# A change to a kernel

A Trainium2 kernel in raw Bass. Each change is traced through the code before it is run; then its result is given, and at the end why.

## The inputs

From the reference program:

~~~python
kernel_name = 'mk_seq_preln_d1_jaxref_r4_a7e169'
~~~

The reference program's inputs, by name, type and shape:

~~~text
L0_attn_x: float32 [4, 512, 512]
L0_attn_w_qkv: float32 [512, 1536]
L0_attn_w_out: float32 [512, 512]
L0_attn_ln_scale: float32 [32]
L0_attn_ln_bias: float32 [32]
L0_ffn_gate_weight: float32 [16, 512]
L0_ffn_expert_bias: float32 [16]
L0_ffn_gate_proj: float32 [16, 256, 512]
L0_ffn_up_proj: float32 [16, 256, 512]
L0_ffn_down_proj: float32 [16, 512, 256]
L0_ffn_shared_gate: float32 [256, 512]
L0_ffn_shared_up: float32 [256, 512]
L0_ffn_shared_down: float32 [512, 256]
~~~

## The kernel

This version passes the check below. Parts that the changes do not touch are left out, as marked.

~~~python
from contextlib import ExitStack
import numpy as np
import concourse.bass as bass
from concourse import mybir
F32 = mybir.dt.float32
F16 = mybir.dt.float16
I32 = mybir.dt.int32
ALU = mybir.AluOpType
ACT = mybir.ActivationFunctionType
AX_X = mybir.AxisListType.X
P = 128
B, N, E = 4, 512, 512
H, D = 16, 32
HG = P // D
NG = H // HG
T = B * N
MB = N // P
EC = E // P
NX, TOPK, NGR, GTOP = 16, 4, 4, 2
GSZ = NX // NGR
FF = 256
FC = FF // P
ROUTE_SCALE = 2.5
EPS = 1e-5
TB = T // P
RT = T * TOPK // P + NX
NT = TB + RT
WC = 32
XW = E + WC
XS, WS = 1024.0, 256.0
QS = 64.0
HMAX = 4096.0
NC6 = EC + FC
HC = NC6 // 2
PIECE = HC * E // 2
JB = T // P
NCOL = NX * JB
CH = NCOL // P
NEG = 1.0e30
class Tile:
    def __init__(self, r, lo):
        self.r, self.lo, self.par = r, lo, lo % 2
    def at(self, d=0):
        return self.lo + d if self.r is None else self.r * 2 + (self.lo + d)
    def plus(self, d):
        return Tile(self.r, self.lo + d)
    def uses(self, d=0):
        return self.lo // 2 + 1 + d if self.r is None else self.r + (self.lo // 2 + 1 + d)
    def is_(self, n):
        return self.r is None and self.lo == n
    def below(self, n):
        return self.r is None and self.lo < n
    def shared(self):
        return self.lo < TB
def tile_pairs(eng, lo, hi, step):
    with eng.Fori(0, (hi - lo) // 2) as r:
        step(Tile(r, lo))
        step(Tile(r, lo + 1))
def constants():
# ... lines 60 to 72 left out
    c["tie16"] = np.tile((e[None, :] < e[:, None]).reshape(1, NX * NX), (P, 1))
    g = np.arange(NGR)
    c["tie4"] = np.tile((g[None, :] < g[:, None]).reshape(1, NGR * NGR), (P, 1))
    c["iota"] = np.tile(np.arange(NCOL)[None, :], (P, 1))
# ... lines 77 to 83 left out
def build(nc, x, w_qkv, w_out, ln_scale, ln_bias, gate_w, expert_bias, w_experts, cst, out):
    ctx = ExitStack()
    with ctx:
        sb = lambda n, s, d=F32: ctx.enter_context(nc.sbuf_tensor(n, s, d))
        sem = lambda n: ctx.enter_context(nc.semaphore(n))
        x1_dram = nc.dram_tensor("x1_scratch", [TB, P, E], F32, kind="Internal").ap()
        xn_dram = nc.dram_tensor("xn_scratch", [T + P, XW], I32, kind="Internal").ap()
        w16_dram = nc.dram_tensor("w16_scratch", [(NX + 1) * P, 2, NC6, E], F16, kind="Internal").ap()
        EW = EC * 2 * FF
        arena = sb("arena", [P, (NX + 1) * EW])
        EARLY = 5
        SPLIT = 3
        stage = arena[:, EARLY * EW:EARLY * EW + 2 * HC * E].rearrange("p (j n) -> p j n", j=2)
        halves = arena[:, EARLY * EW + 2 * HC * E:EARLY * EW + 4 * HC * E].bitcast(F16).rearrange(
            "p (j h n) -> p j h n", j=2, h=2)
        top = [(EARLY + SPLIT) * EW]
        def over(shape):
            n = int(np.prod(shape))
            a = arena[:, top[0]:top[0] + n]
            top[0] += n
            assert top[0] <= (NX + 1) * EW
            return a.rearrange("p (a b) -> p a b", a=shape[0]) if len(shape) == 2 else a
        gu = arena[:].bitcast(F16).rearrange("p (e h c n) -> p e h c n", e=NX + 1, h=2, c=EC)
        low = lambda at, n: arena[:, at * EW:at * EW + n]
        split16 = lambda a: a.bitcast(F16).rearrange("p g (h n) -> p h g n", h=2)
        wqkv = low(0, EC * 3 * E).rearrange("p (a b) -> p a b", a=EC)
        attT = [low(3, NG * N).rearrange("p (a b) -> p a b", a=NG), over([NG, N])]
        q16 = [split16(a) for a in attT]
        k16 = [split16(low(4, NG * N).rearrange("p (a b) -> p a b", a=NG)), split16(over([NG, N]))]
        wout = over([EC, E])
        xnT = over([EC, N])
# ... lines 115 to 120 left out
        C = {k: sb("c_" + k, [P, v.shape[1]]) for k, v in cst.items()}
# ... lines 122 to 139 left out
        sa = lambda n, s, d=F32: att.enter_context(nc.sbuf_tensor(n, s, d))
# ... lines 141 to 168 left out
        sm = lambda n, s, d=F32: moe.enter_context(nc.sbuf_tensor(n, s, d))
# ... lines 170 to 183 left out
        bank = [ctx.enter_context(nc.psum_tensor(f"bank{i}", [P, 512], F32)) for i in range(8)]
        quad = lambda bk: bk[:].rearrange("p (c n) -> p c n", c=4)
        oct16 = lambda bk: bk[:].bitcast(F16).rearrange("p (c n) -> p c n", c=8)
        consts_in, wqkv_in, wout_in, experts_in = map(sem, ("consts_in", "wqkv_in", "wout_in", "experts_in"))
        stage_in = [sem("stage_in0"), sem("stage_in1")]
        halves_out = [sem("halves_out0"), sem("halves_out1")]
        hi_done, lo_done, xhi_done, xn16_ready, up_used = map(sem, (
            "hi_done", "lo_done", "xhi_done", "xn16_ready", "up_used"))
        xin_in, xres_in, x1_out, xn2_out = map(sem, ("xin_in", "xres_in", "x1_out", "xn2_out"))
        memset_done = sem("memset_done")
        var1, std1, xn_ready = sem("var1"), sem("std1"), sem("xn_ready")
        xT_ps, xT_sb, q_ps, k_ps, v_ps = map(sem, ("xT_ps", "xT_sb", "q_ps", "k_ps", "v_ps"))
        q_roped, k_roped, centred, squares, hvar, hstd, qkn_ready = map(sem, (
            "q_roped", "k_roped", "centred", "squares", "hvar", "hstd", "qkn_ready"))
        v_sb, qkT_ps, qkT_sb = sem("v_sb"), sem("qkT_ps"), sem("qkT_sb")
        qk_lo, high_written, norm_known, logits_sb = map(sem, ("qk_lo", "high_written", "norm_known", "logits_sb"))
        p4_done = [sem("p4_done_even"), sem("p4_done_odd")]
        scores_ps, sq_done, p4_masked, pv_done, att_done = map(sem, (
            "scores_ps", "sq_done", "p4_masked", "pv_done", "att_done"))
        proj_ps, x1_ready, var2, std2, xn2_ready = map(sem, ("proj_ps", "x1_ready", "var2", "std2", "xn2_ready"))
        x2T_ps, x2T_sb, logits_ps, scores_sig, sel_ready, pos_ps, ab_ready, tab_ps = map(sem, (
            "x2T_ps", "x2T_sb", "logits_ps", "scores_sig", "sel_ready", "pos_ps", "ab_ready", "tab_ps"))
        xn2_lo, places_here, table_added = map(sem, ("xn2_lo", "places_here", "table_added"))
        count_ps, tiles_known, ids_ps, ids_ready = map(sem, (
            "count_ps", "tiles_known", "ids_ps", "ids_ready"))
        weights_ready, weights_out, zeros_out, weights_here = map(sem, (
            "weights_ready", "weights_out", "zeros_out", "weights_here"))
        numbers = sem("numbers")
        xg_in = [sem("xg_in0"), sem("xg_in1")]
        rows_in = [sem("rows_in0"), sem("rows_in1")]
        wd_in = [sem("wd_in0"), sem("wd_in1")]
        added = sem("added")
        gT_ps, gT_sb, gu_ps, silu_done, h_ready, hT_ps, hT_sb, y_ps, y_sb = map(sem, (
            "gT_ps", "gT_sb", "gu_ps", "silu_done", "h_ready", "hT_ps", "hT_sb", "y_ps", "y_sb"))
        x1r_in = [sem("x1r_in0"), sem("x1r_in1")]
        fin_out = [sem("fin_out0"), sem("fin_out1")]
        ident_in = sem("ident_in")
        NCST = len(cst) - 1 + 6
        upto = lambda b, m: b * MB + m + 1
        v_turn = lambda b, m: b * MB + ((3, 1, 2, 4)[m] if b else m + 1)
        bkA, bkB = bank[4], bank[5]
        block = ctx.enter_context(nc.Block())
        FIRST = 11
        def all_tiles(eng, step, routing):
            for t in range(FIRST):
                step(Tile(None, t))
                routing(t)
            tile_pairs(eng, FIRST, TB - 1, step)
            for t in range(TB - 1, TB + 3):
                step(Tile(None, t))
            tile_pairs(eng, TB + 3, NT - 1, step)
            step(Tile(None, NT - 1))
        @block.sync
        def _(sp):
            sp.dma_start(xin[:], x[0]).then_inc(xin_in, 16)
            sp.dma_start(C["ident"][:], cst["ident"]).then_inc(ident_in, 16)
            sp.dma_start(wqkv, w_qkv).then_inc(wqkv_in, 16)
            for k, v in cst.items():
                if k != "ident":
                    sp.dma_start(C[k][:], v).then_inc(consts_in, 16)
            for j in range(HG):
                if j < 2:
                    sp.dma_start(ln_s[64 * j:64 * j + 64, :], ln_scale[64 * j:64 * j + 64, :]).then_inc(consts_in, 16)
                else:
                    sp.dma_start(ln_b[64 * j - 128:64 * j - 64, :], ln_bias[64 * j - 128:64 * j - 64, :]).then_inc(consts_in, 16)
            sp.dma_start(gwT[:], gate_w).then_inc(consts_in, 16)
            sp.dma_start(ebias[:], expert_bias).then_inc(consts_in, 16)
            sp.dma_start(xres[:], x[0]).then_inc(xres_in, 16)
            sp.dma_start(wout, w_out).then_inc(wout_in, 16)
            sp.wait_ge(memset_done, 1)
            zeros = s_p4[:, 0, 0:2, :].rearrange("p j n -> p (j n)")
            sp.dma_start(xn_dram[T:T + P, :], zeros[:, 0:XW].bitcast(I32)).then_inc(weights_out, 16)
            sp.dma_start(out[T:T + P, :], zeros[:, 0:E]).then_inc(zeros_out, 16)
            def load_half(n):
                if n >= 2:
                    sp.wait_ge(lo_done, 2 * (n - 1))
                e, j = divmod(n, 2)
                sp.dma_start(stage[:, j], w_experts[e][:, j]).then_inc(stage_in[j], 16)
            def store_half(n):
                sp.wait_ge(lo_done, 2 * (n + 1))
                e, j = divmod(n, 2)
                sp.dma_start(w16_dram[e * P:e * P + P, :, HC * j:HC * j + HC, :].rearrange("p h c n -> p h (c n)"),
                             halves[:, j]).then_inc(halves_out[j], 16)
            def load_expert(e):
                sp.dma_start(gu[:, bass.ds(e, 1)].rearrange("p a h c n -> p (a h) (c n)"),
                             w16_dram[bass.ds(e * P, P), :, 0:EC, :].rearrange("p h c n -> p h (c n)")
                             ).then_inc(experts_in, 16)
            def store_weights(b):
                sp.wait_ge(weights_ready, b + 1)
                sp.dma_start(xn_dram[N * b:N * b + N, E:XW].rearrange("(m p) e -> p m e", p=P),
                             wrow[:].bitcast(I32)).then_inc(weights_out, 16)
            def load_rows(t):
                k = t.par
                if not t.below(2):
                    sp.wait_ge(gT_ps, t.at(-1))
                sp.dma_start(xg[:, k, 0:E], xn_dram[bass.ds(t.at() * P, P), 0:E]).then_inc(rows_in[k], 16)
            NH = 2 * (NX + 1)
            load_half(0)
            load_half(1)
            def halves_of(b, lo, hi):
                for n in range(2 * MB * b + lo, 2 * MB * b + hi):
                    store_half(n)
                    load_half(n + 2)
# ... lines 287 to 320 left out
            def load_residual(t):
                sp.dma_start(x1r[:, t.par], x1_dram[bass.ds(t.at(), 1)].rearrange("m p e -> p (m e)")
                             ).then_inc(x1r_in[t.par], 16)
            def store_result(t):
                sp.wait_ge(y_sb, t.at(1))
                sp.dma_start(out[bass.ds(t.at() * P, P), :], yy[:, t.par]).then_inc(fin_out[t.par], 16)
            def load_down(t):
                k = t.par
                if not t.below(2):
                    sp.wait_ge(y_ps, t.at(-1))
                e = 0 if t.shared() else sp.value_load(expert_id[0:1, bass.ds(t.at(-TB), 1)], min_val=0, max_val=NX)
                sp.dma_start(wd[:, k].rearrange("p h c n -> p h (c n)"),
                             w16_dram[bass.ds(e * P, P), :, EC:NC6, :].rearrange("p h c n -> p h (c n)")
                             ).then_inc(wd_in[k], 16)
            def shared_step(t):
                if t.r is not None or t.lo < TB - 2:
                    load_rows(t.plus(2))
                if not t.below(3):
                    store_result(t.plus(-3))
                    load_residual(t.plus(-1))
            def shared_and_expert(t):
                shared_step(t)
                load_expert(t.at(EARLY + SPLIT - 1))
# ... lines 344 to 351 left out
            APART = NX - EARLY - SPLIT
# ... lines 353 to 373 left out
        def _(pe):
            pe.wait_ge(ident_in, 16)
            def transposed_rows(b, src, ready, m, done, bk):
                pe.wait_ge(ready, upto(b, m))
                for c in range(EC):
                    mm = pe.transpose(quad(bk)[:, c], src[:, m, c * P:c * P + P], ident)
                mm.then_inc(done, 1)
            def first_T(b, m, bk):
                transposed_rows(b, xin, xn_ready, m, xT_ps, bk)
            def second_T(b, m, bk):
                transposed_rows(b, xn2[b], xn2_ready, m, x2T_ps, bk)
            def qkv(b, m, w, bk, done):
                pe.wait_ge(xT_sb, upto(b, m))
                for c in range(EC):
                    mm = pe.matmul(bk[:], xnT[:, c, m * P:m * P + P], wqkv[:, c, w * E:w * E + E],
                                   start=(c == 0), stop=(c == EC - 1))
                mm.then_inc(done, 1)
            def qk_transposes(b, m, bq, bk):
                pe.wait_ge(qkn_ready, upto(b, m))
                for w, to in enumerate((bq, bk)):
                    for g in range(NG):
                        mm = pe.transpose(quad(to)[:, g], qkn[:, w * E + g * P:w * E + g * P + P], ident)
                    mm.then_inc(qkT_ps, 1)
            def logits(b, m, bk):
                pe.wait_ge(x2T_sb, upto(b, m))
                for c in range(EC):
                    mm = pe.matmul(bk[:, m * NX:m * NX + NX], x2T[b][:, m, c, :], gwT[:, c, :],
                                   start=(c == 0), stop=(c == EC - 1))
                if m == MB - 1:
                    mm.then_inc(logits_ps, 1)
            def places(b, bk):
                pe.wait_ge(sel_ready, b + 1)
                for m in range(MB):
                    o = bk[:, m * NX:m * NX + NX]
                    pe.matmul(o, C["before"][:], sel[:, m, :], start=True, stop=False)
                    mm = pe.matmul(o, ones[:], seen[:, m, :], start=False, stop=True)
                mm.then_inc(pos_ps, 1)
            def table(b, bk):
                pe.wait_ge(ab_ready, b + 1)
                for h in range(CH):
                    for i in range(MB * TOPK):
                        mm = pe.matmul(bk[:, h * P:h * P + P], rb[:, i, h * P:h * P + P], ra[:, i, :],
                                       start=(i == 0), stop=(i == MB * TOPK - 1))
                mm.then_inc(tab_ps, 1)
# ... lines 418 to 431 left out
            def values(b, i):
                g, kb = divmod(i, MB)
                if kb == 0 and b + g:
                    pe.wait_ge(att_done, b * NG + g)
                for n in range(2):
                    for j in range(HG):
                        if n == 0:
                            pe.wait_ge(p4_masked, b * (NG * MB * HG) + (HG * i + j + 1))
                        r = slice(D * j, D * j + D)
                        w = vtok[b % 2][:, kb, (g * HG + j) * D:(g * HG + j) * D + D] if n == 0 else ones[:, 0:D]
# ... lines 442 to 444 left out
            def projection(b):
                pe.wait_ge(wout_in, 16)
                pe.wait_ge(sq_done, (b + 1) * (NG * MB * HG))
                for g in range(NG):
                    pe.wait_ge(att_done, b * NG + (g + 1))
                    for m in range(MB):
                        mm = pe.matmul(bank[m][:], attT[b % 2][:, g, m * P:m * P + P], wout[:, g, :],
                                       start=(g == 0), stop=(g == NG - 1))
                        if g == NG - 1:
                            mm.then_inc(proj_ps, 1)
# ... lines 455 to 607 left out
            def gather_T(t):
                k = t.par
                if t.shared():
                    pe.wait_ge(rows_in[k], t.uses() * 16)
                else:
                    pe.wait_ge(xg_in[k], t.plus(-TB).uses() * 16)
                if not t.below(2):
                    pe.wait_ge(gT_sb, t.at(-1))
                for c in range(2 * EC):
                    mm = pe.transpose(oct16(bank[k])[:, c], xg[:, k, 0:E].bitcast(F16)[:, c * P:c * P + P], ident16[:])
                mm.then_inc(gT_ps, 1)
            def gate_up(t, e, chunks):
                k = t.par
                for c in chunks:
                    for xh, wh in ((0, 0), (0, 1), (1, 0)):
                        w = gu[:, 0, wh, c, :] if e is None else gu[:, bass.ds(e, 1), wh, c, :]
                        mm = pe.matmul(bank[2 + k][:], xgT[:, k, xh * EC + c, :], w,
                                       start=(c == 0 and xh + wh == 0), stop=(c == EC - 1 and xh == 1))
                return mm
            def hidden_T(t):
                k = t.par
                pe.wait_ge(h_ready, t.at(1))
                if not t.below(1):
                    pe.wait_ge(hT_sb, t.at())
                for c in range(2 * FC):
                    mm = pe.transpose(oct16(bank[4])[:, c], h16[:, k, c // FC, (c % FC) * P:(c % FC) * P + P], ident16[:])
                mm.then_inc(hT_ps, 1)
            def down(t):
                k = t.par
                pe.wait_ge(hT_sb, t.at(1))
                pe.wait_ge(wd_in[k], 16 if t.shared() else t.plus(-TB).uses(1) * 16)
                if not t.below(2):
                    pe.wait_ge(y_sb, t.at(-1))
                for c in range(FC):
                    for hh_, wh in ((0, 0), (0, 1), (1, 0)):
                        mm = pe.matmul(bank[5 + k][:], hT[:, k, hh_ * FC + c, :], wd[:, k, wh, c, :],
                                       start=(c == 0 and hh_ + wh == 0), stop=(c == FC - 1 and hh_ == 1))
                mm.then_inc(y_ps, 1)
            def step(t):
# ... lines 647 to 650 left out
                pe.wait_ge(gT_sb, t.at(1))
                if not t.below(2):
                    pe.wait_ge(h_ready, t.at(-1))
                gate_up(t, e, range(EC - 1))
                if not t.is_(0):
                    hidden_T(t.plus(-1))
                gate_up(t, e, range(EC - 1, EC)).then_inc(gu_ps, 1)
                if not t.is_(NT - 1):
                    gather_T(t.plus(1))
                if not t.is_(0):
                    down(t.plus(-1))
            def routing(t):
# ... lines 663 to 667 left out
                    pe.wait_ge(sel_ready, B + 1)
                    pe.matmul(bank[7][:, 0:NX], ones[:], seen[:, 0, :], start=True, stop=True).then_inc(count_ps, 1)
                elif t == 10:
                    pe.wait_ge(tiles_known, 1)
                    for h in range(CH):
                        pe.matmul(bank[7][:, 0:RT], slot_tab[:, h, :], tile_hot[:, h, :], start=(h == 0), stop=(h == CH - 1))
                    for h in range(CH):
                        mm = pe.matmul(bank[7][:, RT:2 * RT], C["col_id"][:, h * P:h * P + P], tile_hot[:, h, :],
                                       start=(h == 0), stop=(h == CH - 1))
                    mm.then_inc(ids_ps, 1)
            pe.wait_ge(experts_in, 16 * EARLY)
            gather_T(Tile(None, 0))
            all_tiles(pe, step, routing)
            hidden_T(Tile(None, NT - 1))
            down(Tile(None, NT - 1))
        @block.scalar
        def _(act):
            act.wait_ge(memset_done, 1)
            def split_hi(j, q, n):
                a = slice(q * PIECE, q * PIECE + PIECE)
                act.activation(halves[:, j, 0, a], stage[:, j, a], ACT.Copy, scale=WS).then_inc(high_written, 1)
                act.wait_ge(high_written, n)
                act.activation(stage[:, j, a], stage[:, j, a], ACT.Copy, scale=WS).then_inc(hi_done, 1)
            def split_next(b, i):
                j, q = i // 2 % 2, i % 2
                if q == 0:
                    act.wait_ge(stage_in[j], b * (16 * MB) + 16 * (i // 4 + 1))
                    if i >= 4 or b:
                        act.wait_ge(halves_out[j], b * (16 * MB) + 16 * (i // 4))
                split_hi(j, q, b * (NG * MB) + (i + 1))
            def copy_rows(b, m, bk):
                act.wait_ge(x2T_ps, upto(b, m))
                if b < B - 1:
                    act.wait_ge(xn2_lo, upto(b, m))
                act.activation(x2T[b][:, m], quad(bk), ACT.Copy).then_inc(x2T_sb, 1)
            def copy_logits(b, bk):
                act.wait_ge(logits_ps, b + 1)
                act.activation(logit[:], bk[:, 0:MB * NX], ACT.Copy).then_inc(logits_sb, 1)
            def gate_scores(b):
                act.wait_ge(logits_sb, b + 1)
                act.activation(sc[:].rearrange("p m e -> p (m e)"), logit[:], ACT.Sigmoid).then_inc(scores_sig, 1)
            def qkT(b, m, bq, bk, ws=(0, 1)):
                for w in ws:
                    dst, ps = ((q16[b % 2], bq), (k16[b % 2], bk))[w]
                    act.wait_ge(qkT_ps, 2 * upto(b, m) - 1 + w)
                    act.activation(dst[:, 0, :, m * P:m * P + P], quad(ps), ACT.Identity,
                                   bias=ln_b[:, 0:1], scale=ln_s[:, 0:1])
                    if b + m:
                        act.wait_ge(qk_lo, 2 * upto(b, m) - 3 + w)
                    act.activation(qk32[:, w, :].rearrange("p (c n) -> p c n", c=4), quad(ps), ACT.Identity,
                                   bias=ln_b[:, 0:1], scale=ln_s[:, 0:1]).then_inc(qkT_sb, 1)
            def deviation(n):
                act.wait_ge(var1, n)
                act.activation(first[:, 0, :], mv[:, :, 1], ACT.Sqrt, bias=eps[:, 0:1]).then_inc(std1, 1)
            def first_norm(n, ms):
                act.wait_ge(norm_known, n)
                for m in ms:
                    act.activation(xin[:, m, :], xin[:, m, :], ACT.Identity, bias=first[:, 2, m:m + 1],
                                   scale=first[:, 1, m:m + 1]).then_inc(xn_ready, 1)
            def copy_first(b, m, bk):
                act.wait_ge(xT_ps, upto(b, m))
                act.activation(xnT[:, :, m * P:m * P + P], quad(bk), ACT.Copy).then_inc(xT_sb, 1)
            def copy_v(b, m, bk):
                act.wait_ge(v_ps, v_turn(b, m))
                if m == 1 and b >= 2:
                    act.wait_ge(xn2_out, 16 * (b - 1))
                act.activation(vtok[b % 2][:, m, :], bk[:], ACT.Copy).then_inc(v_sb, 1)
            def head_squares(b, m):
                act.wait_ge(centred, upto(b, m))
                act.activation(t2, t1, ACT.Square).then_inc(squares, 1)
            def head_deviation(b, m):
                act.wait_ge(hvar, upto(b, m))
                act.activation(hs[:, 1, :], hs[:, 0, :], ACT.Sqrt, bias=eps[:, 0:1], scale=1.0 / D).then_inc(hstd, 1)
            def row_deviation(b):
                act.wait_ge(var2, b + 1)
                act.activation(sd[:], mv[:, :, 1], ACT.Sqrt, bias=eps[:, 0:1]).then_inc(std2, 1)
            def rows_hi(b):
                for m in range(MB):
                    act.wait_ge(xn2_ready, upto(b, m))
                    act.activation(xn16[b % 2][:, m, 0, :], xn2[b][:, m, :], ACT.Copy, scale=XS).then_inc(xhi_done, 1)
            def fourth(b, i, j):
                act.wait_ge(sq_done, b * (NG * MB * HG) + (HG * i + j + 1))
                if i >= 2:
                    act.wait_ge(pv_done, b * (NG * MB) + (i - 1))
                w = N - P * (i % MB)
                act.activation(s_p4[:, i % 2, j, 0:w], s_sq[:, j, 0:w], ACT.Square).then_inc(p4_done[1], 1)
            def square(b, i, j):
                act.wait_ge(scores_ps, b * (NG * MB * HG) + (HG * i + j + 1))
                if i:
                    act.wait_ge(p4_done[j % 2], b * (NG * MB * 2) + (2 * i - 1 + j // 2))
                w = N - P * (i % MB)
                act.activation(s_sq[:, j, 0:w], bank[j][:, 0:w], ACT.Square, scale=1.0 / (QS * QS)).then_inc(sq_done, 1)
            def ahead(b, i):
                nb, pb, lb, m, p = b + 1, b - 1, b + 2, i // MB, i % MB
                if p == 0 and m:
                    qkT(nb, m - 1, bkA, bkB, (0,))
                elif p == 1:
                    if m:
                        copy_v(nb, m, bkA)
                    elif b:
                        copy_first(nb, 3, bkA)
                    if i == 5 and b:
                        copy_rows(pb, 1, bkB)
                    elif i == 9 and b:
                        copy_logits(pb, bkB)
                        gate_scores(pb)
                    elif i == 13 and lb < B:
                        copy_first(lb, 1, bkB)
                elif i == 10:
                    copy_v(nb, 0, bkB)
                elif i == 3 and b:
                    copy_rows(pb, 0, bkA)
                elif i == 6 and b:
                    copy_rows(pb, 2, bkB)
                elif i == 7 and b:
                    copy_rows(pb, 3, bkA)
                elif i == 11 and lb < B:
                    copy_first(lb, 0, bkA)
                elif i == 14 and lb < B:
                    copy_first(lb, 2, bkB)
            def last_ahead(b, i):
                pb = b - 1
                if i == 3:
                    copy_rows(pb, 0, bkA)
                    copy_rows(pb, 1, bkB)
                elif i == 4:
                    copy_rows(pb, 2, bkA)
                    copy_rows(pb, 3, bkB)
                elif i == 6:
                    copy_logits(pb, bkA)
                    gate_scores(pb)
            def sequence(b):
                nb, lb = b + 1, b + 2
                for i in range(NG * MB):
                    m, p = divmod(i, MB)
                    if nb < B:
# ... lines 804 to 858 left out
            def copy_hidden(t):
                k = t.par
                act.wait_ge(hT_ps, t.at(1))
                if not t.below(2):
                    act.wait_ge(y_ps, t.at(-1))
                act.activation(hT[:, k], oct16(bank[4])[:, 0:2 * FC], ACT.Copy).then_inc(hT_sb, 1)
            def copy_T(t):
                k = t.par
                act.wait_ge(gT_ps, t.at(1))
                if not t.below(2):
                    act.wait_ge(gu_ps, t.at(-1))
                act.activation(xgT[:, k], oct16(bank[k]), ACT.Copy).then_inc(gT_sb, 1)
            def step(t):
                k = t.par
                if not t.is_(0):
                    copy_hidden(t.plus(-1))
                act.wait_ge(gu_ps, t.at(1))
                if not t.below(2):
                    act.wait_ge(up_used, t.at(-1))
                act.activation(sg[:, k], bank[2 + k][:, 0:FF], ACT.Silu, scale=1.0 / (XS * WS)).then_inc(silu_done, 1)
                if not t.is_(NT - 1):
                    copy_T(t.plus(1))
            act.wait_ge(xn16_ready, B)
            copy_T(Tile(None, 0))
            all_tiles(act, step, lambda t: split_next(B, t) if t < 4 else None)
            copy_hidden(Tile(None, NT - 1))
        @block.gpsimd
        def _(pool):
            pool.memset(eps[:], EPS)
            pool.memset(ones[:], 1.0)
            pool.memset(seen[:, 0, :], 0.0)
            pool.memset(slot_tab[:], 0.0)
            pool.memset(wrow[:], 0.0)
            pool.memset(s_p4[:, 0, 0:2, :], 0.0)
            pool.drain()
            pool.memset(tile_hot[:], 0.0).then_inc(memset_done, 1)
            pool.wait_ge(consts_in, 16 * NCST)
            def sequence(b):
                for i in range(NG * MB):
                    for j in range(HG):
                        pool.wait_ge(p4_done[j % 2], b * (NG * MB * 2) + (2 * i + j // 2 + 1))
                        d = s_p4[:, i % 2, j, 0:P]
                        pool.tensor_tensor(d, d, C["causal"][:], ALU.mult).then_inc(p4_masked, 1)
                    split_lo(b, i)
            def split_lo(b, i):
                j, q = i // 2 % 2, i % 2
                a = slice(q * PIECE, q * PIECE + PIECE)
                pool.wait_ge(hi_done, b * (NG * MB) + (i + 1))
                pool.tensor_tensor(halves[:, j, 1, a], stage[:, j, a], halves[:, j, 0, a], ALU.subtract
                                   ).then_inc(lo_done, 1)
            for b in range(B):
                sequence(b)
            for i in range(4):
                split_lo(B, i)
            def weight(t):
                k = t.par
                pool.wait_ge(gT_ps, t.at(1))
                pool.wait_ge(h_ready, t.at(-1))
                e = pool.value_load(expert_id[0:1, bass.ds(t.at(-TB), 1)], min_val=0, max_val=NX)
                pool.tensor_copy(wr[:, k:k + 1], xg[:, k, E:XW].bitcast(F32)[:, bass.ds(e, 1)]
                                 ).then_inc(weights_here, 1)
            def gather_numbers(t, again=False):
                if not t.below(TB + 2):
                    pool.wait_ge(xg_in[t.par], t.plus(-TB).uses(0 if again else -1) * 16)
                pool.tensor_copy(gidx[:, t.par:t.par + 1], row_id[:, bass.ds(t.at(-TB), 1)]).then_inc(numbers, 1)
            def scatter_numbers(t):
                pool.tensor_copy(sidx[:, t.par:t.par + 1], row_id[:, bass.ds(t.at(-TB), 1)]).then_inc(numbers, 1)
            def gather(t):
                k = t.par
                pool.indirect_dma_start(out=xg[:, k], out_offset=None, in_=xn_dram,
                                        in_offset=bass.IndirectOffsetOnAxis(ap=gidx[:, k:k + 1], axis=0)
                                        ).then_inc(xg_in[k], 16)
            def scatter(t):
                k = t.par
                pool.indirect_dma_start(out=out, out_offset=bass.IndirectOffsetOnAxis(ap=sidx[:, k:k + 1], axis=0),
                                        in_=yy[:, k], in_offset=None, compute_op=ALU.add).then_inc(added, 16)
            def weight_and_rows(t):
                weight(t.plus(-2))
                pool.wait_ge(weights_here, t.at(-1 - TB))
                pool.wait_ge(numbers, t.at(-1 - TB) * 2 if not t.below(TB + 4) else t.at(2 - TB))
                if t.is_(NT - 1):
                    gather_numbers(t.plus(-1), again=True)
                else:
                    gather_numbers(t.plus(1))
                gather(t)
            def step(t):
                weight_and_rows(t)
                pool.wait_ge(y_sb, t.at(-3))
                pool.wait_ge(added, t.at(-4 - TB) * 16)
                scatter_numbers(t.plus(-3))
                scatter(t.plus(-4))
# ... lines 950 to 990 left out
        def _(dve):
            heads = lambda a: a.rearrange("p (h d) -> p h d", d=D)
            per_head = lambda a: a.unsqueeze(2).to_broadcast([P, 2 * H, D])
            def norm_stats(m, src, last):
                dve.bn_stats(st[:, m, :], src[:, m, :])
                if last is not None:
                    dve.drain()
                    for k in range(MB):
                        i = dve.bn_aggr(mv[:, k, :], st[:, k, :])
                    i.then_inc(last, 1)
            def normed(dst, src, ready):
                dve.reciprocal(sd[:], sd[:])
                dve.drain()
                for m in range(MB):
                    dve.tensor_scalar(dst[:, m, :], src[:, m, :], mv[:, m, 0:1], sd[:, m:m + 1],
                                      ALU.subtract, ALU.mult).then_inc(ready, 1)
            fl = lambda a: a.rearrange("p m e -> p (m e)")
            n1, n2 = MB * NGR, MB * NGR * 2
# ... lines 1009 to 1012 left out
            def compare(val, n):
                q = "p (m e f) -> p m e f"
                c1 = cmp1[:, 0:MB * n * n].rearrange(q, m=MB, e=n)
                c2 = cmp2[:, 0:MB * n * n].rearrange(q, m=MB, e=n)
                f = val.unsqueeze(2).to_broadcast([P, MB, n, n])
                e = val.unsqueeze(3).to_broadcast([P, MB, n, n])
                dve.tensor_tensor(c1, f, e, ALU.is_gt)
                dve.tensor_tensor(c2, f, e, ALU.is_equal)
                dve.drain()
            def ranks(dst, n, tie):
                q = "p (m e f) -> p m e f"
                c1 = cmp1[:, 0:MB * n * n].rearrange(q, m=MB, e=n)
                c2 = cmp2[:, 0:MB * n * n].rearrange(q, m=MB, e=n)
                dve.tensor_tensor(c2, c2, tie.rearrange("p (e f) -> p e f", e=n).unsqueeze(1).to_broadcast(
                    [P, MB, n, n]), ALU.mult)
                dve.drain()
                dve.tensor_tensor(c1, c1, c2, ALU.add)
                dve.drain()
                dve.tensor_reduce(dst, c1, AX_X, ALU.add)
                dve.drain()
# ... lines 1033 to 1051 left out
            def group_choice():
                gs = gp[:, 6, 0:n1].rearrange("p (m g) -> p m g", m=MB)
                compare(gs, NGR)
                ranks(gp[:, 7, 0:n1].rearrange("p (m g) -> p m g", m=MB), NGR, C["tie4"][:])
                dve.tensor_scalar(gp[:, 5, 0:n1], gp[:, 7, 0:n1], float(GTOP), None, ALU.is_lt)
                dve.drain()
                dve.tensor_scalar(gp[:, 4, 0:n1], gp[:, 5, 0:n1], NEG, -NEG, ALU.mult, ALU.add)
                dve.tensor_tensor(groups(mb[:]), groups(bi[:]), member(gp[:, 5, 0:n1]), ALU.mult)
                dve.drain()
                dve.tensor_tensor(groups(mb[:]), groups(mb[:]), member(gp[:, 4, 0:n1]), ALU.add)
                dve.drain()
            def expert_choice():
                ranks(rank[:], NX, C["tie16"][:])
                dve.tensor_scalar(sel[:], rank[:], float(TOPK), None, ALU.is_lt)
                dve.drain()
                for m in range(MB):
                    i = dve.tensor_tensor(seen[:, m + 1, :], seen[:, m, :], sel[:, m, :], ALU.add)
                    if m == MB - 1:
                        i.then_inc(sel_ready, 1)
                    dve.drain()
# ... lines 1072 to 1088 left out
            def chosen(dst, val, read=None):
                c1 = cmp1[:, 0:MB * TOPK * NX].rearrange("p (m k e) -> p m k e", m=MB, k=TOPK)
                i = dve.tensor_tensor(c1, oh, val, ALU.mult)
                if read is not None:
                    i.then_inc(read, 1)
                dve.drain()
                dve.tensor_reduce(dst, c1, AX_X, ALU.add)
                dve.drain()
            def choice_values():
                chosen(ek[:], C["iota"][:, 0:NX].unsqueeze(1).unsqueeze(1).to_broadcast([P, MB, TOPK, NX]))
# ... lines 1099 to 1114 left out
            def place_rows(m):
                for i in range(m * TOPK, m * TOPK + TOPK):
                    dve.tensor_scalar(ra[:, i, :], C["iota"][:, 0:P], kf[:, 0, i:i + 1], None, ALU.is_equal)
                    k = dve.tensor_scalar(rb[:, i, :], C["iota"][:], kf[:, 1, i:i + 1], tok4[:, i // TOPK:i // TOPK + 1],
                                          ALU.is_equal, ALU.mult)
                if m == MB - 1:
                    k.then_inc(ab_ready, 1)
            def add_table(b, bk):
                dve.wait_ge(tab_ps, b + 1)
                dve.tensor_tensor(slot_tab[:].rearrange("p h r -> p (h r)"), slot_tab[:].rearrange("p h r -> p (h r)"),
                                  bk[:, 0:NCOL], ALU.add).then_inc(table_added, 1)
            def first_norm_stats(n):
                dve.wait_ge(xin_in, n * 16)
                for m in range(MB):
                    norm_stats(m, xin, var1 if m == MB - 1 else None)
            def first_norm(n):
                dve.wait_ge(std1, n)
                dve.reciprocal(first[:, 1, :], first[:, 0, :])
                dve.drain()
                dve.scalar_tensor_tensor(out=first[:, 2, :], in0=mv[:, :, 0], scalar=-1.0, in1=first[:, 1, :],
                                         op0=ALU.mult, op1=ALU.mult).then_inc(norm_known, 1)
            def finish(b, g):
                blocks = lambda a: a.rearrange("p (c i) -> p c i", i=D)
                a = attT[b % 2][:, g, :]
                dve.wait_ge(pv_done, b * (NG * MB) + (g * MB + MB))
                dve.transpose(a, bank[7][:])
                dve.drain()
                dve.reciprocal(inv[:], blocks(a)[:, :, 0])
                dve.drain()
                dve.transpose(blocks(a), inv[:].unsqueeze(2).to_broadcast([P, N // D, D]))
                dve.drain()
                dve.tensor_tensor(a, bank[6][:], a, ALU.mult).then_inc(att_done, 1)
            def split_qk(b, m):
                for w, dst in enumerate((q16[b % 2], k16[b % 2])):
                    dve.wait_ge(qkT_sb, 2 * upto(b, m) - 1 + w)
                    dve.tensor_tensor(dst[:, 1, :, m * P:m * P + P], qk32[:, w, :].rearrange("p (c n) -> p c n", c=4),
                                      dst[:, 0, :, m * P:m * P + P], ALU.subtract).then_inc(qk_lo, 1)
            def rope(b, m, w, src, ready, done):
                dve.wait_ge(ready, upto(b, m))
                cos = C["rope_cos"][:, m * D:m * D + D].unsqueeze(1).to_broadcast([P, H, D])
                ps, a1, a2 = heads(src[:]), heads(t1[:, w * E:w * E + E]), heads(t2[:, w * E:w * E + E])
                dve.tensor_tensor(a1, ps, cos, ALU.mult)
                for h in range(2):
                    lo, hi = h * D // 2, (1 - h) * D // 2
                    sin = C["rope_sin"][:, m * D + lo:m * D + lo + D // 2].unsqueeze(1).to_broadcast([P, H, D // 2])
                    i = dve.tensor_tensor(a2[:, :, lo:lo + D // 2], ps[:, :, hi:hi + D // 2], sin, ALU.mult)
                i.then_inc(done, 1)
            def rope_q(b, m, src):
                dve.drain()
                rope(b, m, 0, src, q_ps, q_roped)
            def rope_k(b, m, src):
                rope(b, m, 1, src, k_ps, k_roped)
            def centre(b, m):
                dve.drain()
                dve.tensor_tensor(t1, t1, t2, ALU.add)
                dve.drain()
                dve.tensor_reduce(hs[:, 0, :], heads(t1), AX_X, ALU.add)
                dve.drain()
                dve.tensor_scalar(hs[:, 0, :], hs[:, 0, :], 1.0 / D, None, ALU.mult)
                dve.drain()
                dve.tensor_tensor(heads(t1), heads(t1), per_head(hs[:, 0, :]), ALU.subtract).then_inc(centred, 1)
            def head_variance(b, m):
                dve.wait_ge(squares, upto(b, m))
                dve.tensor_reduce(hs[:, 0, :], heads(t2), AX_X, ALU.add).then_inc(hvar, 1)
            def head_normed(b, m):
                dve.wait_ge(hstd, upto(b, m))
                dve.reciprocal(hs[:, 2, :], hs[:, 1, :])
                dve.drain()
                if b + m:
                    dve.wait_ge(qkT_ps, 2 * (b * MB + m))
                dve.tensor_tensor(heads(qkn[:]), heads(t1), per_head(hs[:, 2, :]), ALU.mult).then_inc(qkn_ready, 1)
            def fourths(b, i):
                kb = i % MB
                if i >= 2:
                    dve.wait_ge(pv_done, b * (NG * MB) + (i - 1))
                for j in (0, 2):
                    dve.wait_ge(sq_done, b * (NG * MB * HG) + (HG * i + j + 1))
                    s2 = s_sq[:, j, 0:N - P * kb]
                    dve.tensor_tensor(s_p4[:, i % 2, j, 0:N - P * kb], s2, s2, ALU.mult).then_inc(p4_done[0], 1)
            def rows_lo(b):
                for m in range(MB):
                    dve.wait_ge(xhi_done, upto(b, m))
                    i = dve.scalar_tensor_tensor(out=xn16[b % 2][:, m, 1, :], in0=xn2[b][:, m, :], scalar=XS,
                                                 in1=xn16[b % 2][:, m, 0, :], op0=ALU.mult, op1=ALU.subtract)
                    i.then_inc(xn2_lo, 1)
                dve.drain()
                dve.engine_nop().then_inc(xn16_ready, 1)
            def row_stats():
                for m in range(MB):
                    norm_stats(m, xres, var2 if m == MB - 1 else None)
            def row_normed(b):
                if b < B - 1:
                    dve.wait_ge(x1_out, 16 * (b + 1))
                dve.wait_ge(std2, b + 1)
                normed(xn2[b], xres, xn2_ready)
            def add_residual(b):
                dve.wait_ge(xres_in, b * 16 + 16)
                for m in range(MB):
                    dve.wait_ge(proj_ps, upto(b, m))
                    dve.tensor_tensor(xres[:, m, :], xres[:, m, :], bank[m][:], ALU.add).then_inc(x1_ready, 1)
                dve.drain()
            def ahead(b, i):
                nb, lb, m, p = b + 1, b + 2, i // MB, i % MB
                if p == 1 and m:
                    finish(b, m - 1)
                elif p == 2 and (m < MB - 1 or lb < B):
                    rope_q(nb if m < MB - 1 else lb, (m + 1) % MB, bkA)
                elif p == 3 and (m < MB - 1 or lb < B):
                    rope_k(nb if m < MB - 1 else lb, (m + 1) % MB, bkB)
            def behind(b, i):
                nb, pb, lb, m, p = b + 1, b - 1, b + 2, i // MB, i % MB
                if p == 0:
                    if m:
                        split_qk(nb, m - 1)
                    head_variance(nb, m)
                elif p == 1:
                    head_normed(nb, m)
                elif p == 3 and (m < MB - 1 or lb < B):
                    centre(nb if m < MB - 1 else lb, (m + 1) % MB)
                if i == 4 and lb < B:
                    first_norm_stats(lb + 1)
                if i == 6 and lb < B:
                    first_norm(lb + 1)
                if b == 0:
                    return
                if i == 0:
                    row_stats()
                elif i == 1:
                    row_normed(pb)
                elif i == 2:
                    if b >= 2:
                        add_table(b - 2, bkB)
                    rows_lo(pb)
                elif i == 9:
                    group_sums(pb)
                elif i == 10:
                    group_choice()
                    compare(mb[:], NX)
                elif i == 12:
                    expert_choice()
                elif i == 14:
                    choice_weights(pb)
                    choice_values()
                elif i == 15:
                    choice_places(pb, bkA)
            def last_behind(b, i):
                pb = b - 1
                if i == 0:
                    row_stats()
                elif i == 1:
                    add_table(pb - 1, bkB)
                    row_normed(pb)
                elif i == 2:
                    rows_lo(pb)
                elif i == 6:
                    group_sums(pb)
                elif i == 7:
                    group_choice()
                elif i == 8:
                    compare(mb[:], NX)
                elif i == 9:
                    expert_choice()
                elif i == 10:
                    choice_weights(pb)
                elif i == 11:
                    choice_values()
                    choice_places(pb, bkB)
                elif 12 <= i < 12 + MB:
                    place_rows(i - 12)
            def sequence(b):
                nb, lb = b + 1, b + 2
                for i in range(NG * MB):
                    if nb < B:
                        ahead(b, i)
                        fourths(b, i)
                        behind(b, i)
                    else:
                        if i % MB == 1 and i > 1:
                            finish(b, i // MB - 1)
                        fourths(b, i)
                        last_behind(b, i)
                if nb < B:
                    finish(b, NG - 1)
                    split_qk(nb, 3)
                    if b:
                        for m in range(MB):
                            place_rows(m)
                else:
                    finish(b, NG - 1)
                    add_table(b - 1, bkA)
                add_residual(b)
            first_norm_stats(1)
            first_norm(1)
            dve.wait_ge(consts_in, 16 * NCST)
            dve.wait_ge(memset_done, 1)
            dve.tensor_copy(ident16[:], C["ident16"][:])
            dve.tensor_scalar(ln_s[:], ln_s[:], QS, None, ALU.mult)
            dve.tensor_scalar(ln_b[:], ln_b[:], QS, None, ALU.mult)
            dve.wait_ge(weights_out, 16)
            dve.wait_ge(zeros_out, 16)
# ... lines 1315 to 1371 left out
            def find_rows():
                dve.wait_ge(ids_ps, 1)
                dve.tensor_scalar(free[:], bank[7][:, 0:RT], 0.0, C["free_row"][:, 0:1], ALU.is_equal, ALU.mult)
                dve.drain()
                dve.scalar_tensor_tensor(out=free[:], in0=bank[7][:, 0:RT], scalar=-1.0, in1=free[:],
                                         op0=ALU.add, op1=ALU.add)
                dve.tensor_copy(expert_id[:], bank[7][:, RT:2 * RT])
                dve.drain()
                dve.tensor_copy(row_id[:], free[:]).then_inc(ids_ready, 1)
# ... lines 1381 to 1401 left out
            def hidden(t):
# ... lines 1403 to 1423 left out
                dve.scalar_tensor_tensor(out=h16[:, k, 1], in0=h, scalar=hsc[:, k, 2:3], in1=h16[:, k, 0],
                                         op0=ALU.mult, op1=ALU.subtract).then_inc(h_ready, 1)
            def output(t):
                k = t.par
# ... lines 1428 to 1441 left out
            def step(t):
                hidden(t)
                if not t.is_(0):
                    output(t.plus(-1))
            all_tiles(dve, step, routing)
            output(Tile(None, NT - 1))
def kernel(**inputs):
# ... lines 1449 to 1458 left out
    arrays = {
# ... lines 1460 to 1462 left out
        "ln_scale": put(np.tile(a["attn_ln_scale"], HG)[:, None]),
        "ln_bias": put(np.tile(a["attn_ln_bias"], HG)[:, None]),
        "gate_w": put(a["ffn_gate_weight"].T.reshape(EC, P, NX).transpose(1, 0, 2)),
        "expert_bias": put(np.tile(a["ffn_expert_bias"][None, :], (P, 1))),
# ... lines 1467 to 1470 left out
    dram = lambda n, v: nc.dram_tensor(n, v.shape, F32, kind="ExternalInput").ap()
    aps = {k: dram(k, v) for k, v in arrays.items()}
    cst = {k: dram("const_" + k, v) for k, v in consts.items()}
    out = nc.dram_tensor("out", (T + P, E), F32, kind="ExternalOutput").ap()
# ... lines 1475 to 1479 left out
~~~

## The check

Each version is built for the chip and then run in the instruction-level simulator with its race detector on. The run must end, and the outputs must be finite and agree with the reference within bounds. A version can fail by a data race, a semaphore race, a deadlock, NaN or inf, wrong values, a read of memory that it has not written, or a refusal by the build. The simulator fills memory that was never written with NaN and refuses most reads of bytes that still belong to an earlier tile.

## Change 1, to the kernel above

~~~diff
--- before.py
+++ after.py
@@ -203,6 +203,7 @@
         proj_ps, x1_ready, var2, std2, xn2_ready = map(sem, ("proj_ps", "x1_ready", "var2", "std2", "xn2_ready"))
         x2T_ps, x2T_sb, logits_ps, scores_sig, sel_ready, pos_ps, ab_ready, tab_ps = map(sem, (
             "x2T_ps", "x2T_sb", "logits_ps", "scores_sig", "sel_ready", "pos_ps", "ab_ready", "tab_ps"))
+        lo_dve = sem("lo_dve")
         xn2_lo, places_here, table_added = map(sem, ("xn2_lo", "places_here", "table_added"))
         count_ps, tiles_known, ids_ps, ids_ready = map(sem, (
             "count_ps", "tiles_known", "ids_ps", "ids_ready"))
@@ -254,13 +255,19 @@
             zeros = s_p4[:, 0, 0:2, :].rearrange("p j n -> p (j n)")
             sp.dma_start(xn_dram[T:T + P, :], zeros[:, 0:XW].bitcast(I32)).then_inc(weights_out, 16)
             sp.dma_start(out[T:T + P, :], zeros[:, 0:E]).then_inc(zeros_out, 16)
+            def wait_lo(n):
+                b = n // (2 * MB)
+                if b in (0, B - 1):
+                    sp.wait_ge(lo_dve, 2 * (n % (2 * MB) + 1) + (NG * MB if b else 0))
+                else:
+                    sp.wait_ge(lo_done, 2 * (n + 1) - NG * MB * (1 if b < B else 2))
             def load_half(n):
                 if n >= 2:
-                    sp.wait_ge(lo_done, 2 * (n - 1))
+                    wait_lo(n - 2)
                 e, j = divmod(n, 2)
                 sp.dma_start(stage[:, j], w_experts[e][:, j]).then_inc(stage_in[j], 16)
             def store_half(n):
-                sp.wait_ge(lo_done, 2 * (n + 1))
+                wait_lo(n)
                 e, j = divmod(n, 2)
                 sp.dma_start(w16_dram[e * P:e * P + P, :, HC * j:HC * j + HC, :].rearrange("p h c n -> p h (c n)"),
                              halves[:, j]).then_inc(halves_out[j], 16)
@@ -683,8 +690,11 @@
         @block.scalar
         def _(act):
             act.wait_ge(memset_done, 1)
-            def split_hi(j, q, n):
+            def split_hi(j, q, n, once):
                 a = slice(q * PIECE, q * PIECE + PIECE)
+                if once:
+                    act.activation(halves[:, j, 0, a], stage[:, j, a], ACT.Copy, scale=WS).then_inc(hi_done, 1)
+                    return
                 act.activation(halves[:, j, 0, a], stage[:, j, a], ACT.Copy, scale=WS).then_inc(high_written, 1)
                 act.wait_ge(high_written, n)
                 act.activation(stage[:, j, a], stage[:, j, a], ACT.Copy, scale=WS).then_inc(hi_done, 1)
@@ -694,7 +704,7 @@
                     act.wait_ge(stage_in[j], b * (16 * MB) + 16 * (i // 4 + 1))
                     if i >= 4 or b:
                         act.wait_ge(halves_out[j], b * (16 * MB) + 16 * (i // 4))
-                split_hi(j, q, b * (NG * MB) + (i + 1))
+                split_hi(j, q, max(b - 1, 0) * (NG * MB) + (i + 1) if b < B else (B - 2) * (NG * MB) + (i + 1), b in (0, B - 1))
             def copy_rows(b, m, bk):
                 act.wait_ge(x2T_ps, upto(b, m))
                 if b < B - 1:
@@ -899,7 +909,8 @@
                         pool.wait_ge(p4_done[j % 2], b * (NG * MB * 2) + (2 * i + j // 2 + 1))
                         d = s_p4[:, i % 2, j, 0:P]
                         pool.tensor_tensor(d, d, C["causal"][:], ALU.mult).then_inc(p4_masked, 1)
-                    split_lo(b, i)
+                    if b not in (0, B - 1):
+                        split_lo(b, i)
             def split_lo(b, i):
                 j, q = i // 2 % 2, i % 2
                 a = slice(q * PIECE, q * PIECE + PIECE)
@@ -1199,6 +1210,12 @@
                     i.then_inc(xn2_lo, 1)
                 dve.drain()
                 dve.engine_nop().then_inc(xn16_ready, 1)
+            def split_lo(b, i):
+                j, q = i // 2 % 2, i % 2
+                a = slice(q * PIECE, q * PIECE + PIECE)
+                dve.wait_ge(hi_done, b * (NG * MB) + (i + 1))
+                dve.scalar_tensor_tensor(out=halves[:, j, 1, a], in0=stage[:, j, a], scalar=WS, in1=halves[:, j, 0, a],
+                                         op0=ALU.mult, op1=ALU.subtract).then_inc(lo_dve, 1)
             def row_stats():
                 for m in range(MB):
                     norm_stats(m, xres, var2 if m == MB - 1 else None)
@@ -1287,12 +1304,18 @@
                     if nb < B:
                         ahead(b, i)
                         fourths(b, i)
+                        if i and b == 0:
+                            split_lo(b, i - 1)
                         behind(b, i)
                     else:
                         if i % MB == 1 and i > 1:
                             finish(b, i // MB - 1)
                         fourths(b, i)
+                        if i:
+                            split_lo(b, i - 1)
                         last_behind(b, i)
+                if b in (0, B - 1):
+                    split_lo(b, NG * MB - 1)
                 if nb < B:
                     finish(b, NG - 1)
                     split_qk(nb, 3)
~~~

### Trace

**Step 1. The hunks.**
- Semaphores: `lo_dve` is added.
- sync: `wait_lo(n)` chooses `lo_dve` or `lo_done` by `b = n // 8`. `load_half` and `store_half` call it.
- scalar: `split_hi(j, q, n, once)`. With `once` there is one activation, stage to `halves[:, j, 0, a]`, incrementing `hi_done`. The in-place scaling of `stage` and its `high_written` are skipped.
- scalar: `split_next` passes a new `high_written` count and `b in (0, B - 1)`.
- gpsimd: `split_lo(b, i)` is skipped for b = 0 and 3.
- vector: a new `split_lo` writes `halves[:, j, 1, a]` and increments `lo_dve`.
- vector `sequence`: it calls `split_lo(b, i - 1)` after `fourths`, and piece 15 after the loop.

**Step 2. Do the `wait_lo` counts match the increments?** There are 34 halves, two pieces each: 16 pieces per b for b = 0..3, then 4 for b = 4.
- n=0: `lo_dve` 2. n=7: 16. Vector makes 16 in b=0.
- n=8: b=1, `lo_done` 18-16 = 2. n=15: 16. n=16: 34-16 = 18. n=23: 32. Pool makes 32 over b=1,2.
- n=24: `lo_dve` 2+16 = 18. n=31: 32, the vector total.
- n=32: b=4, 66-32 = 34. n=33: 36. Pool's last `split_lo(B, i)` brings 33 to 36.

`load_half(n)` used 2(n-1), which equals 2((n-2)+1), so `wait_lo(n - 2)` keeps the meaning. Every count is reachable and exact.

**Step 3. Is `high_written` right?** It rises only for b = 1, 2, 4. For b=1 the argument is max(0,0)*16+i+1, so 1..16. For b=2 it is 17..32. For b=4 it is 2*16+i+1 = 33..36. Each equals the number issued so far, so the in-place rewrite of `stage` still follows its own read. `hi_done` rises once per piece in both branches, so b*16+i+1 holds for Pool and Vector alike.

**Step 4. Can a single semaphore be raised by two engines?** `hi_done` is raised by scalar only, `lo_dve` by vector only, `lo_done` by gpsimd only. No wait can be met by a foreign increment.

**Step 5. Is `stage` safe in the one-pass form?** Load n arrives through `stage_in[j]`. Scalar waits for it at q=0 and reads. Vector waits `hi_done`, which follows that wait, then reads. The next load into slot j is `load_half(n + 2)`, after `wait_lo(n)`, which needs both vector pieces, each of which needed scalar's activation. Both readers are therefore finished. For n=10 (b=1), `wait_lo(8)` asks `lo_done` 2, the two Pool pieces of half 8. At the seam, `load_half(8)` uses `wait_lo(6)`, `lo_dve` 14, which are pieces 12 and 13 of half 6. The right reader is named.

**Step 6. Is `halves` safe across the change of engine?** Piece (1,0) is written low by Pool into slot 0, last written by Vector for half 6. The chain is `lo_dve` 14, `store_half(6)`, `halves_out[0]` at 64, then scalar's `act.wait_ge(halves_out[j], 64 + 0)`, `hi_done` 17, Pool. Piece (1,2) goes the same way by half 7 and slot 1. Pool to Vector at b=3 closes with 192 in the same manner, and b=4 with 256: half 30 asks `lo_dve` 30, and half 31 asks 32. The DMA semaphores reach full multiples of 16 per store.

**Step 7. Values and legality.** The old low part was f16(256·w − hi), with 256·w stored first. The new one is `(stage * WS) - hi` in one instruction; 256 is a power of two, so the product is exact in fp32 and the result is the same. The operands are an fp32 tensor, an immediate, and an fp16 tensor, with fp16 out in SBUF, the form `rows_lo` already uses with its `scalar=XS`. All start at partition 0, so the two-input quadrant hang of the Trainium skill's VectorE page does not arise.

**Step 8. Do the neighbours on Vector lose an order?** The new instruction touches only `stage` and `halves`. `behind` starts `centre` with its own drain, and `head_variance` and `head_normed` wait on scalar semaphores. Nothing in Vector reads `halves` afterwards, so no same-engine read after write appears.

**Step 9. Can Vector's new wait deadlock?** At iteration i Vector waits for scalar piece i-1. Scalar's `sequence` is left out, so the place of `split_next` is unseen. Under the natural place, inside iteration i-1, the piece needs `stage_in` and `halves_out` only.
- b=0, i=1: piece 0 needs load 0 alone.
- i=5: piece 4 needs half 0 stored and half 2 loaded, i.e. `lo_dve` 2, made at Vector iteration 2.
- i=7: piece 6 needs half 1, `lo_dve` 4, made at iteration 4.
- i=15: piece 14 needs half 5, `lo_dve` 12, made at iteration 12.

There are always about three iterations of slack. Piece 15 is waited for after `behind(b, 15)`, so a scalar `head_squares` that waits for `centred` from there is served first.

**Step 10. Can the sync queue close a cycle?** Sync serves its waits in order, and lines 287 to 320 are left out. In b=0 the vector wait fed by sync inside the loop is `xin_in` 48 at `behind(0, 4)`. `split_lo(0, 3)` stands before it, so halves 0 and 1 can be stored without it; half 2 needed `fourths(0, 5)` in the old code too, which is already past it. In b=3, `row_normed(2)` waits `x1_out` 48 at i=1, while half 24 completes only at i=2. That would hang only if sync stored half 24 before x1 of batch 2, whose data exist since `add_residual(2)`. The weights of batch 2 come at i=10, when Vector needs piece 9 and so halves up to 26 stored, finished at i=6. A queue in time order satisfies this, but the printed lines do not show it.

**Step 11. Does some other wait still use the old `lo_done` total?** Among the printed lines, only the two replaced ones waited for it. Loads over the stage area by `load_expert` come at tile steps; their guard is left out. A wait of 68 there would hang, but none is visible.

**Step 12. Weighing.** Counts, buffers, values and operands all close. The riskiest new access is Vector's read of `stage[:, j, a]` against the next load, closed by `wait_lo(n - 2)` in `load_half`. What remains is a possible cycle through the unseen order of the sync and scalar queues, which nothing printed supports. The forecast is that the version passes, with a hang as the second possibility.

Verdict before the run: it passes the check (chance of passing: 83 in 100).

### Result

The version passed the check. It also gave the right result on a Trainium2 chip.

## Why change 1 passed

A near version failed with a semaphore race:

~~~text
SemaphoreRace: DVE (I-8624) increments semaphore 109:lo_done from 48 to 49 and is not ordered after SP (I-196)'s wait for it >= 48, which can be met by Pool (I-6886) (incremented it to 48) and also by this update: on hardware the wait may pass after either.
~~~

From that version to this one:

~~~diff
--- before.py
+++ after.py
@@ -204,4 +204,5 @@
         x2T_ps, x2T_sb, logits_ps, scores_sig, sel_ready, pos_ps, ab_ready, tab_ps = map(sem, (
             "x2T_ps", "x2T_sb", "logits_ps", "scores_sig", "sel_ready", "pos_ps", "ab_ready", "tab_ps"))
+        lo_dve = sem("lo_dve")
         xn2_lo, places_here, table_added = map(sem, ("xn2_lo", "places_here", "table_added"))
         count_ps, tiles_known, ids_ps, ids_ready = map(sem, (
@@ -255,11 +256,17 @@
             sp.dma_start(xn_dram[T:T + P, :], zeros[:, 0:XW].bitcast(I32)).then_inc(weights_out, 16)
             sp.dma_start(out[T:T + P, :], zeros[:, 0:E]).then_inc(zeros_out, 16)
+            def wait_lo(n):
+                b = n // (2 * MB)
+                if b in (0, B - 1):
+                    sp.wait_ge(lo_dve, 2 * (n % (2 * MB) + 1) + (NG * MB if b else 0))
+                else:
+                    sp.wait_ge(lo_done, 2 * (n + 1) - NG * MB * (1 if b < B else 2))
             def load_half(n):
                 if n >= 2:
-                    sp.wait_ge(lo_done, 2 * (n - 1))
+                    wait_lo(n - 2)
                 e, j = divmod(n, 2)
                 sp.dma_start(stage[:, j], w_experts[e][:, j]).then_inc(stage_in[j], 16)
             def store_half(n):
-                sp.wait_ge(lo_done, 2 * (n + 1))
+                wait_lo(n)
                 e, j = divmod(n, 2)
                 sp.dma_start(w16_dram[e * P:e * P + P, :, HC * j:HC * j + HC, :].rearrange("p h c n -> p h (c n)"),
@@ -1209,5 +1216,5 @@
                 dve.wait_ge(hi_done, b * (NG * MB) + (i + 1))
                 dve.scalar_tensor_tensor(out=halves[:, j, 1, a], in0=stage[:, j, a], scalar=WS, in1=halves[:, j, 0, a],
-                                         op0=ALU.mult, op1=ALU.subtract).then_inc(lo_done, 1)
+                                         op0=ALU.mult, op1=ALU.subtract).then_inc(lo_dve, 1)
             def row_stats():
                 for m in range(MB):
~~~

The place where it could most easily have broken is the change of engine for the low pieces: Vector makes batches 0 and 3, Pool makes batches 1, 2 and the last four pieces. The line that keeps it right is `.then_inc(lo_dve, 1)`, with `wait_lo` choosing the semaphore by `n // (2 * MB)`. `lo_done` is then raised by Pool alone and `lo_dve` by Vector alone, each in its queue's order, and each wait names one maker's count.

The near version kept one count. Vector made 16, Pool took it to 48, and Vector's `split_lo(3, 0)` made 49. SP's wait for 48 belongs to half 23: `store_half(23)` or `load_half(25)`; the message does not say which. Piece (3, 0) lies in slot 0, so its `hi_done` chain needs `halves_out[0]` at 192, which covers half 22. Nothing orders it after a wait for half 23 in slot 1, or after Pool's increment to 48 that this wait counts. Vector's increment could thus stand in for Pool's last one, and SP could store or overwrite half 23 too early. That harm on a chip is possible, not run.

The rule comes from the message: an increment by another engine that can also meet a wait must be ordered after that wait or after the increments that the wait counts. Here, half 23 asks `lo_done` 32, Pool's total at the end of batch 2, and Vector cannot add to it.

The trace in hindsight. Step 4 decided it: one raising engine per semaphore, with step 2's counts (32 for half 23, 18 for half 24) and step 6's seams.

Step 8 is false where it says "Nothing in Vector reads `halves` afterwards": each later `split_lo` reads `halves[:, j, 0, a]`, written by scalar and guarded by `hi_done`. Vector itself writes only index 1, which it never reads, so the conclusion stands.

Steps 9 to 11 rested on left-out lines: the place of `split_next`, the sync order, and the guard before `load_expert`. The passing run settles that no such cycle or stale total of 68 stops this program. It also bears out the arithmetic and operand form of step 7.

To carry over. When part of a stream of work moves to another engine, check that each wait on its counting semaphore can be met by one set of increments only, or that the increments it does not count are ordered after the wait or after the increments it counts, above all at the seams where the maker changes; slot-wise DMA waits may order one slot and leave the other open.
